# A change to a kernel

A Trainium2 kernel in raw Bass. Each change is traced through the code before it is run; then its result is given, and at the end why.

## The inputs

The reference program's inputs, by name, type and shape:

~~~text
x: float32 [12500, 256]
src: int32 [200000]
dst: int32 [200000]
edge_weight: float32 [200000]
L0_gnn_W: float32 [2, 4, 256, 32]
L0_gnn_b: float32 [2, 4, 32]
L0_gnn_att: float32 [1, 4, 64]
L0_gnn_scale: float32 [2, 4, 32]
L0_gnn_offset: float32 [2, 4, 32]
L1_gnn_W_msg: float32 [512, 256]
L1_gnn_b_msg: float32 [256]
L1_gnn_W_upd: float32 [512, 256]
L1_gnn_b_upd: float32 [256]
L1_gnn_gamma: float32 [256]
L1_gnn_beta: float32 [256]
~~~

## The kernel

This version passes the check below. Parts that the changes do not touch are left out, as marked.

~~~python
import concourse.bass as bass
from concourse import mybir
from contextlib import ExitStack
f32 = mybir.dt.float32
i32 = mybir.dt.int32
bf16 = mybir.dt.bfloat16
ALU = mybir.AluOpType
ACT = mybir.ActivationFunctionType
AX = mybir.AxisListType
N = 12500
E = 200000
NT = 98
# ... lines 13 to 20 left out
NC = 13
NB = 100
LANES = 125
COLS = 16
CAP = 48
PW = 5 * CAP + 2
LROWS = 19
LC = LROWS * 128
ZROW = NT * LROWS
C_ID, C_IO, C_LT, C_PID, C_STEP, C_DUMP = 0, 128, 256, 384, 385, 398
CW = 399
AW = 12032
A_M = 3
A_ROW = A_M + 2
A_BIAS = A_ROW + 3 + 2 + 15 + 1
A_CNT = A_BIAS + 4
A_FLAG = A_CNT + 2
# ... lines 38 to 45 stand in the diff
U_KEYS = {"u0": 4, "u1": 3}
U_EDGE = {"u0": 12, "u1": 12}
U_ROOT = 2 + 16
U_NORM = 7 + U_ROOT
U_X1 = 11 + U_ROOT + U_NORM
U_MID = U_X1 + 2
U_FIN = 5 + 2 * U_NORM
FIRSTS = [(2, c0, min(c0 + 4, NC)) for c0 in range(0, NC, 4)]
TABS = [(kind, c0, min(c0 + 4, NC)) for kind in range(2) for c0 in range(0, NC, 4)]
SHARED = {"b_" + n: ("s_" + m, NB) for n, m in (("hs", "oh"), ("me", "pr"), ("mm", "rk"), ("rc", "L"), ("rv", "F"), ("s2", "O"), ("sc", "lb"),
                                                ("sq", "ev"), ("var", "e2"), ("xc", "eq"), ("z", "or"), ("y", "pay"))}
SHARED.update({"d_xt" + g: ("a_xt" + g, 16 * (13 if g == "0" else 12)) for g in "012"})
# ... lines 58 to 96 left out
def sorting(e, body):
    for j in range(NB + 3):
        body(j, j % 4, j // 4, j < NP)
def uses(i, g, d, u):
    return i + ((g - d) // u + 1)
# ... lines 102 to 107 left out
def gnn(nc, x, xT, src, dst, srcB, dstB, ewB, dst0, W0, b0, att, scale, offset, Wm, bm, Wu, bu, gam, bet, cst, out):
    ctx = ExitStack()
    with ctx:
# ... lines 111 to 113 left out
        def S(name):
            name = SHARED[name][0] if name in SHARED else name
            if name not in sems:
                sems[name] = ctx.enter_context(nc.semaphore("q_" + name))
            return sems[name]
        def base(name):
            return SHARED[name][1] if name in SHARED else 0
        def waitn(e, name, v):
            if not isinstance(v, int) or v > 0:
                e.wait_ge(S(name), v + base(name))
        def dram(name, shape, dt=f32):
            return nc.dram_tensor(name, shape, dt).ap()
        srcT = dram("d_src", (CROWS, 128), i32)
        dstT = dram("d_dst", (CROWS, 128), i32)
        d_tile = dram("d_tile", (NC, 128), i32)
# ... lines 129 to 131 left out
        runs_l = d_l.rearrange("(a b c) -> a b c", b=CAP, c=2)
# ... lines 133 to 141 left out
        big = sb("big", [128, NT + 1, 256])
        tabE = sb("tabE", [128, NGT, 2, 4])
        tabD = sb("tabD", [128, NGT, 4], i32)
        tabN = sb("tabN", [128, NGT, 4])
        tabS = sb("tabS", [128, NGT, 4], i32)
# ... lines 147 to 150 left out
        trow = sb("trow", [NC, 128], i32)
        trowE = sb("trowE", [NC, 128], i32)
        zer = sb("zer", [128, 256])
        flg = sb("flg", [128, 1], i32)
# ... lines 155 to 171 left out
            def take(*shape):
                n = 1
                for s in shape:
                    n *= s
                v = buf[:, at[0]:at[0] + n]
                at[0] += n
                assert at[0] <= buf.shape[1], at[0]
                if len(shape) == 1:
                    return v
                names = "abcd"[:len(shape)]
                return v.rearrange(f"p ({' '.join(names)}) -> p {' '.join(names)}",
                                   **{k: s for k, s in zip(names, shape)})
            return take
        PS = [ctx.enter_context(nc.psum_tensor(f"ps{i}", [128, 512], f32)) for i in range(8)]
        s_const, s_w, s_pad, s_tab, s_dl = (S(n) for n in ("const", "w", "pad", "tab", "dl"))
        s_A = S("A")
        s_Ap, s_At, s_tl = (S(n) for n in ("Ap", "At", "tl"))
# ... lines 189 to 193 left out
        def q2(ap):
            return ap.rearrange("p (a b) -> p a b", a=2)
        def b16(v):
            return v.bitcast(bf16)
        def grid(v, n):
            return v.rearrange("p (a b) -> p a b", b=n)
        take = carve(big[:, :, :].rearrange("p a b -> p (a b)"))
        dst_i = take(1600).bitcast(i32)
        nxt_i = take(1600).bitcast(i32)
        row_i = take(1600).bitcast(i32)
        junk = take(1600)
        junk2 = take(1600)
        brow = take(3, 256)
        bpart = take(3, 256)
        brem = take(3, 256)
        bsum = take(3, 256)
        bbf = take(3, 128).bitcast(bf16)
        gS = take(NC, 128)
        gD = take(NC, 128)
        g13, h13 = (v[:, 0:NC * NT].rearrange("p (a b) -> p a b", a=NC) for v in (junk, junk2))
# ... lines 214 to 220 stand in the diff
        ngb = b16(take(64))
        ltb = b16(take(64))
        take = carve(flat)
        OHS = [b16(take((NT * COLS + 32) // 2)) for _ in range(4)]
        LB = [b16(take(NT // 2)) for _ in range(2)]
        PR = [grid(b16(take(NT * COLS // 2)), NT) for _ in range(2)]
        EQ = [grid(b16(take(120)), COLS - 1) for _ in range(2)]
        RK = grid(b16(take(COLS)), 2)
        OHR = grid(b16(take(CAP * COLS // 2)), CAP)
        PAY = [grid(b16(take(COLS * PW // 2)), PW) for _ in range(2)]
        EV = [take(5 * CAP + 1) for _ in range(2)]
        TK = [take(2 * CAP) for _ in range(2)]
        REC = [take(2 * CAP) for _ in range(4)]
        def ohs(v):
            return v[:, 0:NT * COLS].rearrange("p (c n) -> p c n", n=NT)
        def twos(v):
            return v.rearrange("p c (n t) -> p c n t", t=2)
        take = carve(A)
        padi = take(128).bitcast(i32)
        cnt = take(100)
        before = take(100)
        diag = take(100)
        thr, first, rows, part, lower, flag, wide = (take(1) for _ in range(7))
        ri = take(1).bitcast(i32)
        st, fi, la, nf, bA, bB, dC = (take(100) for _ in range(7))
        st_i, fi_i, la_i, le_i = (take(100).bitcast(i32) for _ in range(4))
        tS, cS, tfl = (take(NC) for _ in range(3))
# ... lines 248 to 261 stand in the diff
        UN = take(2, 128)
        srB = take(1600).bitcast(i32)
        dsB = take(1600).bitcast(i32)
        wB = take(1600)
        take = carve(A, top)
        gR = take(NC, 256)
        wi = take(NS).bitcast(i32)
        sli = take(NS).bitcast(i32)
        gE = take(NC * NT).rearrange("p (a b) -> p a b", a=NC)
        hE = take(NC * NT).rearrange("p (a b) -> p a b", a=NC)
        take = carve(A)
        OH = [take(4, 128) for _ in range(2)]
# ... lines 274 to 283 left out
        def FS(j):
            return q2(PS[1 + j % 2][:, 0:256])
# ... lines 286 to 290 left out
        take = carve(A)
# ... lines 292 to 294 left out
        take = carve(tabE[:, :, :, :].rearrange("p a b c -> p (a b c)"))
# ... lines 296 to 307 left out
        take = carve(big[:, :, :].rearrange("p a b -> p (a b)"))
        uS = take(1600).bitcast(i32)
        uD = take(1600).bitcast(i32)
        uW = take(1600)
        ukf, uct, ufl, udk, uwc = (take(1) for _ in range(5))
        uki, uk2, uix = (take(1).bitcast(i32) for _ in range(3))
# ... lines 314 to 319 left out
        v6 = take(4).bitcast(i32)
        def pair(t, j):
            return t[bass.ds(j * 256, 256), :].rearrange("(b p) c -> p b c", p=128)
# ... lines 323 to 326 left out
        def bc2(ap):
            return ap.unsqueeze(1).to_broadcast([128, 2, ap.shape[1]])
# ... lines 329 to 336 left out
        def done(j, last, lag=0):
            return isinstance(j, int) and not 0 <= j - lag < last
# ... lines 339 to 358 left out
        def _(e):
# ... lines 360 to 364 left out
            e.dma_start(srB[0:LANES, :], srcB).then_inc(S("s_in"), 16)
            e.dma_start(dsB[0:LANES, :], dstB).then_inc(S("s_in"), 16)
            e.dma_start(wB[0:LANES, :], ewB).then_inc(S("s_in"), 16)
# ... lines 368 to 372 left out
            for t, q in ((srcT, zer[:, 0:128].bitcast(i32)), (dstT, padi)):
                e.dma_start(t[1562:1563, 64:128], q[0:1, 0:64]).then_inc(s_tab, 16)
                e.dma_start(t[1563:1664, :], q[0:101, :]).then_inc(s_tab, 16)
            e.dma_start(rows_l[0:14 * 128, :].rearrange("(b p) c -> p b c", p=128),
                        zer[:, :].unsqueeze(1).to_broadcast([128, 14, 256])).then_inc(S("s_lz"), 16)
# ... lines 378 to 390 left out
            e.dma_start(scb[:, :], scale.rearrange("(a o) h d -> a (o h d)", a=1).to_broadcast([128, 256])).then_inc(s_w, 16)
# ... lines 392 to 394 left out
            def loadt(p, buf, j, g):
# ... lines 396 to 399 left out
                else:
                    e.dma_start(buf[g % 4], xT.rearrange("(k p) n -> p k n", p=128)[:, :, bass.ds(j * 256, 256)])\
# ... lines 402 to 410 left out
            def load(j, g, i):
# ... lines 412 to 414 left out
                if q >= 0:
                    waitn(e, "a_gm", q + 1)
                    e.dma_start(pair(d_t, q), TS[q % 4]).then_inc(S(f"a_ts{q % 4}"), 16)
# ... lines 418 to 489 left out
        def _(e):
# ... lines 491 to 494 left out
            e.indirect_dma_start(out=row_i[0:NT + 1, :], out_offset=None, in_=dst.rearrange("(p c) -> p c", p=125),
                                 in_offset=bass.IndirectOffsetOnAxis(ap=ri[0:NT + 1, :], axis=0)).then_inc(S("Ar"), 16)
            e.wait_ge(s_tab, 16 * 8)
            e.wait_ge(s_A, A_CHUNK)
            for k, (t, d) in enumerate(((dstF, gD.bitcast(i32)), (srcF, gS.bitcast(i32)))):
                for cc in range(NC):
                    e.indirect_dma_start(out=d[:, cc, :], out_offset=None, in_=t,
                                         in_offset=bass.IndirectOffsetOnAxis(ap=cI[:, cc:cc + 1], axis=1)).then_inc(S(f"Ag{k}"), 16)
            e.wait_ge(s_w, 16 * 13)
            e.wait_ge(S("s_prep"), S_PREP)
            e.wait_ge(S("s_lz"), 32)
            def sort(j, g, i, a):
                h = g % 2
                if not done(j, NB, 3):
                    q = 1 - h
# ... lines 510 to 525 stand in the diff
                                         in_=rec, in_offset=None).then_inc(S("s_sc"), 16)
            sorting(e, sort)
            e.wait_ge(S("s_sc"), 16 * NB)
            for g in range(4):
                e.wait_ge(S(f"a_ts{g}"), 16 * (13 if g == 0 else 12))
            e.wait_ge(S("tb"), T_CHUNK)
            for cc in range(NC):
                e.indirect_dma_start(out=gR[:, cc, :], out_offset=None, in_=rows_l,
                                     in_offset=bass.IndirectOffsetOnAxis(ap=cIe[:, cc:cc + 1], axis=0)).then_inc(S("tg"), 16)
            e.wait_ge(S("tb"), T_DONE)
            e.wait_ge(s_tl, 64)
            def gath0(j, g, i):
                waitn(e, "e_d", j - 3)
                for k in range(4):
                    e.indirect_dma_start(out=GB[g][:, k, :], out_offset=None, in_=d_t,
                                         in_offset=bass.IndirectOffsetOnAxis(ap=tabD[:, j, k:k + 1], axis=0)).then_inc(S(f"e_g{g}"), 16)
# ... lines 542 to 546 left out
            def gath(j, g, i):
                waitn(e, "f_ag", 2 * (j - 7))
                for k in range(4):
                    e.indirect_dma_start(out=G1[j % 8][:, k, :], out_offset=None, in_=d_p,
                                         in_offset=bass.IndirectOffsetOnAxis(ap=tabS[:, j, k:k + 1], axis=0)).then_inc(S(f"f_g{j % 8}"), 16)
            drive(e, NG, 4, gath)
            finished(e)
            def slow():
                e.dma_start(uS[0:LANES, :], srcB).then_inc(S("u_l"), 16)
                e.dma_start(uD[0:LANES, :], dstB).then_inc(S("u_l"), 16)
                e.dma_start(uW[0:LANES, :], ewB).then_inc(S("u_l"), 16)
                e.dma_start(wm[:, :, 0:256], Wm[0:256, :].rearrange("(k p) n -> p k n", p=128)).then_inc(S("u_l"), 16)
                e.dma_start(wm[:, :, 256:512], Wm[256:512, :].rearrange("(k p) n -> p k n", p=128)).then_inc(S("u_l"), 16)
                e.dma_start(scb[:, :], scale.rearrange("(a o) h d -> a (o h d)", a=1).to_broadcast([128, 256])).then_inc(S("u_l"), 16)
                def clear(j, g, i):
                    for a in (acc0, acc1):
                        e.dma_start(a[bass.ds(j * 128, 128), :], zer[:, :]).then_inc(S("u_z"), 16)
                looped(e, NT + 1, clear)
                e.wait_ge(S("u_z"), 32 * (NT + 1))
                def edges(name, tables, acc):
                    def one(j, g, i):
                        waitn(e, name + "v", j * U_EDGE[name] + U_KEYS[name])
                        go(e)
                        for t, k, o in tables:
                            e.indirect_dma_start(out=o[0:LANES, :], out_offset=None, in_=t,
                                                 in_offset=bass.IndirectOffsetOnAxis(ap=k[0:LANES, :], axis=0)).then_inc(S(name + "g"), 16)
                        waitn(e, name + "v", j * U_EDGE[name] + U_EDGE[name])
                        go(e)
                        e.indirect_dma_start(out=acc, out_offset=bass.IndirectOffsetOnAxis(ap=uix[0:LANES, :], axis=0),
                                             in_=uO[0:LANES, :], in_offset=None, compute_op=ALU.add).then_inc(S(name + "s"), 16)
# ... lines 577 to 579 left out
                def middle(j, g, i):
# ... lines 581 to 583 left out
                    e.dma_start(vA, acc0[bass.ds(j * 128, 128), :]).then_inc(S("u_m"), 16)
                    e.dma_start(vX, d_xp[bass.ds(j * 128, 128), :]).then_inc(S("u_m"), 16)
                    waitn(e, "umv", j * U_MID + U_X1)
                    go(e)
                    e.dma_start(d_x1[bass.ds(j * 128, 128), :], vN).then_inc(S("u_s"), 16)
                    waitn(e, "umv", j * U_MID + U_MID)
                    go(e)
                    e.dma_start(d_p[bass.ds(j * 128, 128), :], vPQ[:, 0:256]).then_inc(S("u_s"), 16)
                    e.dma_start(d_q[bass.ds(j * 128, 128), :], vPQ[:, 256:512]).then_inc(S("u_s"), 16)
# ... lines 593 to 597 left out
                def final(j, g, i):
# ... lines 599 to 601 left out
                    e.dma_start(vA, acc1[bass.ds(j * 128, 128), :]).then_inc(S("u_m"), 16)
                    e.dma_start(vX, d_x1[bass.ds(j * 128, 128), :]).then_inc(S("u_m"), 16)
# ... lines 604 to 607 left out
                    else:
                        e.dma_start(out[bass.ds(j * 128, 128), :], vN).then_inc(S("u_o"), 16)
# ... lines 610 to 613 left out
        def _(e):
            e.wait_ge(s_pad, 3)
            for n, (kind, c0, c1) in enumerate(TABS + FIRSTS):
                e.wait_ge(s_Ap, n + 3)
                v = PS[n % 2][:, 0:(c1 - c0) * 128].rearrange("p (a b) -> p a b", b=4)
                if kind == 0:
                    e.activation(tabN[:, c0 * 32:c1 * 32, :], v, ACT.Copy, scale=-1.0).then_inc(s_At, 1)
                elif kind == 1:
                    e.activation(tabS[:, c0 * 32:c1 * 32, :], v, ACT.Copy).then_inc(s_At, 1)
                else:
                    e.activation(tabK[:, c0 * 32:c1 * 32, :], v, ACT.Copy).then_inc(s_At, 1)
            def sort(j, g, i, a):
                h = g % 2
                if not done(j, NB):
                    waitn(e, "s_L", j + 1)
                    waitn(e, "s_pr", j - 1)
                    e.activation(LB[h][0:LANES, :], PS[h][0:LANES, 0:NT], ACT.Copy).then_inc(S("s_lb"), 1)
                    waitn(e, "s_F", j - 1)
# ... lines 632 to 646 stand in the diff
                    waitn(e, "a_lk", q + 1)
                    for b in range(2):
                        for d in range(4):
# ... lines 650 to 657 stand in the diff
            for n, (kind, c0, c1) in enumerate(TABS):
                e.wait_ge(S("tp"), n + 2)
                v = PS[n % 2][:, 0:(c1 - c0) * 128]
                if kind == 0:
                    e.activation(wi[:, c0 * 128:c1 * 128], v, ACT.Copy).then_inc(S("ta"), 1)
                else:
                    e.activation(tabE[:, c0 * 32:c1 * 32, 1, :], v.rearrange("p (a b) -> p a b", b=4), ACT.Copy).then_inc(S("ta"), 1)
            e.wait_ge(S("tb"), T_DONE)
            e.activation(iotaP, iota, ACT.Copy).then_inc(S("e_io"), 1)
            def edge0(j, g, i):
                if not done(j, NG, 1):
                    q = (g - 1) % 4
                    waitn(e, f"e_g{q}", 64 * uses(i, g, 1, 4))
                    for k in range(4):
                        a = e.activation(GB[q][:, k, :], GB[q][:, k, :], ACT.Copy, scale=tabE[:, j - 1, 1, k:k + 1])
                    a.then_inc(S("e_sw"), 1)
            def own(j, o):
                if o == 1:
                    waitn(e, "d_mm", j + 1)
                    e.activation(FS(j), FS(j), ACT.Relu).then_inc(S("d_re"), 1)
# ... lines 678 to 684 left out
            def node(p, o):
# ... lines 686 to 695 left out
                if o == 12:
# ... lines 697 to 699 left out
                    for b in range(2):
                        e.activation(XN[:, b, :], X1[p % 2][:, b, :], ACT.Identity,
                                     bias=sb2(p, 104 + b, 1), scale=sb2(p, 102 + b, 1)).then_inc(S("b_nm"), 1)
                if o == 14:
                    waitn(e, "b_mm", 3 * p)
                    waitn(e, "b_tr", p + 1)
                    e.activation(XT1, q4(PS[3][:, :]), ACT.Copy).then_inc(S("b_xt"), 1)
                if o == 16:
                    waitn(e, "b_s4", 16 * p)
                    waitn(e, "b_mm", 3 * p + 1)
                    e.activation(PB, q2(PS[3][:, :]), ACT.Copy).then_inc(S("b_pq"), 1)
                if o == 18:
                    waitn(e, "b_mm", 3 * p + 2)
                    e.activation(big[:, 2 * p + 1:2 * p + 3, :], q2(PS[3][:, :]), ACT.Copy).then_inc(S("b_pq"), 1)
                if o == 20:
                    waitn(e, "b_s3", 16 * (p + 1))
                    waitn(e, "b_mm", 3 * p + 3)
                    e.activation(PB, q2(PS[3][:, :]), ACT.Copy).then_inc(S("b_pq"), 1)
# ... lines 718 to 725 left out
            def onehot(j):
                waitn(e, "f_ag", 2 * (j - 3))
                for k in range(4):
                    s = e.activation(OH1[j % 4][:, k, :], iota, ACT.Square, bias=tabN[:, j, k:k + 1])
                s.then_inc(S("f_sq"), 1)
                waitn(e, "f_sq", j + 1)
                e.activation(OH1[j % 4], OH1[j % 4], ACT.Relu, scale=-1.0, bias=1.0).then_inc(S("f_oh"), 1)
            onehot(0)
            def node1(p, o):
                u = UH[p % 3]
                if o == 1:
                    waitn(e, "g_mm", p)
                    waitn(e, "g_tr", p + 1)
                    for b in range(2):
                        a = e.activation(AT[:, 2 * b:2 * b + 2, :], q4(PG[:, :])[:, 2 * b:2 * b + 2, :], ACT.Copy,
                                         scale=has[:, 2 * p + b:2 * p + b + 1])
                    a.then_inc(S("g_at"), 1)
                if o == 4:
                    waitn(e, "g_h", p + 1)
                    e.activation(u, u, ACT.Relu).then_inc(S("g_re"), 1)
# ... lines 746 to 748 left out
                if o == 9:
                    waitn(e, "g_a1", 2 * (p + 1))
                    waitn(e, "g_rn", p + 1)
                    for b in range(2):
                        e.activation(u[:, b, :], u[:, b, :], ACT.Identity,
                                     bias=sm(p, 104 + b, 1), scale=sm(p, 102 + b, 1)).then_inc(S("g_n1"), 1)
# ... lines 755 to 757 left out
                if o == 16:
                    waitn(e, "g_rm", p + 1)
                    for b in range(2):
                        e.activation(u[:, b, :], u[:, b, :], ACT.Identity,
                                     bias=sm(p, 54 + b, 1), scale=sm(p, 52 + b, 1)).then_inc(S("g_n2"), 1)
            for g in range(F_END):
                if g + 1 < NG:
                    onehot(g + 1)
                if g < NG:
                    waitn(e, "f_m", 2 * (g + 1))
                    e.activation(G1[g % 8], G1[g % 8], ACT.Relu).then_inc(S("f_re"), 1)
# ... lines 769 to 771 left out
        def _(e):
# ... lines 773 to 789 left out
            def bias(o, n):
# ... lines 791 to 795 left out
            e.wait_ge(S("s_prep"), S_PREP)
            e.wait_ge(s_At, len(TABS + FIRSTS))
            def sort(j, g, i, a):
                h = g % 2
                if not done(j, NB):
                    waitn(e, "s_lb", j - 1)
                    t = tfp[0:LANES, j * COLS:j * COLS + COLS, 0]
                    b15 = [LANES, COLS, COLS - 1]
                    o = grid(PS[h][:, 256:496], COLS - 1)
                    e.matmul(o, idb[0:LANES, :], t[:, 0:COLS - 1].unsqueeze(1).to_broadcast(b15), start=True, stop=False)
                    e.matmul(o, ngb[0:LANES, :], t.unsqueeze(2).to_broadcast(b15), start=False, stop=False)
                    e.matmul(o, idb[0:LANES, :], msk[0:LANES], start=False, stop=True)
                    waitn(e, "s_oh", j + 1)
                    for k in range(COLS):
                        m = e.matmul(PS[h][:, 0:NT], ltb[0:LANES, :], OHS[g][0:LANES, k * NT:(k + 1) * NT],
                                     start=(k == 0), stop=(k == COLS - 1))
                    m.then_inc(S("s_L"), 1)
                if not done(j, NB, 1):
                    q = 1 - h
# ... lines 815 to 826 stand in the diff
                    for b in range(2):
                        m = half(PS[6 + h][:, b * 128:(b + 1) * 128], XT0[g], b, 128, 0)
                    m.then_inc(S("a_mm"), 1)
                if not done(j, NB, 2):
                    waitn(e, "s_ev", j - 3)
                    waitn(e, "s_pay", j - 1)
                    for k in range(COLS):
                        m = e.matmul(PS[4 + h][:, 0:5 * CAP + 1], OHS[(g - 2) % 4][0:LANES, k * NT:k * NT + 128],
                                     PAY[h][0:LANES, k, 0:5 * CAP + 1],
                                     start=(k == 0), stop=(k == COLS - 1))
                    m.then_inc(S("s_O"), 1)
            sorting(e, sort)
            e.wait_ge(S("tb"), T_CNT)
            e.matmul(PS[6][:, 0:NT + 1], ones[0:NT, :], dg[0:NT, 0:NT + 1], start=True, stop=True).then_inc(S("tp"), 1)
            e.wait_ge(S("tg"), 16 * NC)
# ... lines 842 to 856 left out
            def node(p, o):
# ... lines 858 to 865 left out
                if o in (15, 17, 19):
# ... lines 867 to 869 left out
                    for b in range(2):
# ... lines 871 to 874 left out
                        if n != 1:
                            m = bias(v, 1 + n // 2)
                    m.then_inc(S("b_mm"), 1)
            def edge0(j, g, i):
                if not done(j, NG, 1):
# ... lines 880 to 938 left out
            def slow():
                def edges(name):
                    def one(j, g, i):
                        waitn(e, name + "v", j * U_EDGE[name] + 1)
                        e.transpose(PS[0][0:LANES, 0:LANES], ukf[0:LANES, :].to_broadcast([LANES, LANES]), ident[0:LANES, 0:LANES])\
                         .then_inc(S(name + "p"), 1)
                        waitn(e, name + "v", j * U_EDGE[name] + U_EDGE[name] - 1)
                        e.matmul(PS[1][0:LANES, 0:256], uE[0:LANES, 0:LANES], uM[0:LANES, :], start=True, stop=True)\
# ... lines 947 to 950 left out
                def middle(j, g, i):
# ... lines 952 to 958 left out
                    bias(PS[3][:, 0:256], 1).then_inc(S("ump"), 1)
# ... lines 960 to 962 left out
                def final(j, g, i):
# ... lines 964 to 972 left out
                    bias(PS[5][:, 0:256], 2).then_inc(S("ufp"), 1)
# ... lines 974 to 976 left out
        def _(e):
# ... lines 978 to 992 left out
            m = [0]
            def P1(ins):
                m[0] += 1
                ins.then_inc(S("s_prep"), 1)
                e.wait_ge(S("s_prep"), m[0])
            L = slice(0, LANES)
            P1(e.tensor_copy(ltb, ltri))
            P1(e.tensor_copy(idb, ident))
            P1(e.tensor_scalar(ngb, ident, -1.0, None, ALU.mult))
            P1(e.tensor_copy(iotaB, iota))
            b15 = [128, COLS, COLS - 1]
            P1(e.tensor_tensor(msk, iota[:, 0:COLS - 1].unsqueeze(1).to_broadcast(b15),
# ... lines 1005 to 1013 stand in the diff
            def doubled(v):
# ... lines 1015 to 1031 stand in the diff
            e.wait_ge(s_w, 16 * 13)
            A1(e.memset(onesb[:, :], 1.0))
            A1(e.memset(bsum[0:3], 0.0))
            for k in range(3):
                A1(e.tensor_copy(bbf[0:3], brow[0:3]))
                A1(e.tensor_copy(bpart[0:3], bbf[0:3]))
                A1(e.tensor_tensor(brow[0:3], brow[0:3], bpart[0:3], ALU.subtract))
                A1(e.tensor_scalar(brem[0:3], bpart[0:3], c[0:3, C_ID + k:C_ID + k + 1], None, ALU.mult))
                A1(e.tensor_tensor(bsum[0:3], bsum[0:3], brem[0:3], ALU.add))
            A1(e.tensor_copy(b3[:, :, :], bsum[0:3]))
            assert n[0] == A_BIAS
            e.wait_ge(S("Ar"), 16)
            A1(e.tensor_copy(junk2[0:NT + 1, :], row_i[0:NT + 1, :]))
            A1(e.tensor_scalar(junk[0:NT + 1, :], junk2[0:NT + 1, :], thr[0:NT + 1, :], 0.0, ALU.is_lt, ALU.add,
# ... lines 1046 to 1053 left out
            A1(e.tensor_tensor(dC[:, 0:NT], st[:, 1:NT + 1], st[:, 0:NT], ALU.subtract))
# ... lines 1055 to 1068 left out
            A1(e.tensor_tensor(dC[:, 1:NT], fi[:, 1:NT], fi[:, 0:NT - 1], ALU.subtract))
            b13 = [128, NC, NT - 1]
            A1(e.tensor_tensor(g13[:, :, 0:NT - 1], a[:, 1:NT].unsqueeze(1).to_broadcast(b13),
                               c[:, C_STEP:C_STEP + NC].unsqueeze(2).to_broadcast(b13), ALU.is_le))
            A1(e.tensor_tensor(h13[:, :, 0:NT - 1], g13[:, :, 0:NT - 1], dC[:, 1:NT].unsqueeze(1).to_broadcast(b13), ALU.mult))
            A1(e.tensor_reduce(tS, g13[:, :, 0:NT - 1], AX.X, ALU.add))
            A1(e.tensor_reduce(cS, h13[:, :, 0:NT - 1], AX.X, ALU.add))
            A1(e.tensor_copy(tI, tS))
            A1(e.scalar_tensor_tensor(tfl, c[:, C_STEP:C_STEP + NC], 128.0, cS, ALU.mult, ALU.add))
# ... lines 1078 to 1081 left out
            b98 = [128, NC, NT]
            A1(e.tensor_tensor(g13, a[:, 0:NT].unsqueeze(1).to_broadcast(b98),
                               c[:, C_STEP:C_STEP + NC].unsqueeze(2).to_broadcast(b98), ALU.is_equal))
            A1(e.tensor_reduce(nf[:, 0:NC], g13, AX.X, ALU.max))
            A1(e.tensor_scalar(nf[:, 0:NC], nf[:, 0:NC], -1.0, 1.0, ALU.mult, ALU.add))
# ... lines 1087 to 1089 left out
            A1(e.tensor_reduce(ovF, fsl[:, 0:NT], AX.X, ALU.max))
            A1(e.tensor_scalar(ovF, ovF, 0.0, None, ALU.is_gt))
            A1(e.tensor_scalar(tfl, tS, 128.0, None, ALU.mult))
            e.wait_ge(S("Ag0"), 16 * NC)
            A1(e.tensor_tensor(gD, gD.bitcast(i32), tfl.unsqueeze(2).to_broadcast([128, NC, 128]), ALU.subtract))
            assert n[0] == A_LOC
            e.wait_ge(S("Ag1"), 16 * NC)
            A1(e.tensor_copy(gS, gS.bitcast(i32)))
            for h in range(2):
                P1(e.memset(PAY[h][:, :, 5 * CAP:PW], 1.0))
            for g in range(4):
                P1(e.memset(OHS[g][:, NT * COLS:], 0.0))
# ... lines 1102 to 1146 stand in the diff
                    e.scalar_tensor_tensor(sm(q, 16, 8), sm(q, 0, 8), 0.2, sm(q, 0, 8), ALU.mult, ALU.max).then_inc(S("a_lk"), 1)
            sorting(e, sort)
            m = [0]
            def T1(ins):
                m[0] += 1
# ... lines 1152 to 1158 stand in the diff
            T1(e.tensor_copy(nrow[B], nri[B]))
            T1(e.tensor_tensor(ovA[B], run[B], lim[B], ALU.is_gt))
            T1(e.scalar_tensor_tensor(dg[B, NT:NT + 1], cm[B], float(CAP), ovA[B], ALU.is_gt, ALU.add))
            T1(e.tensor_scalar(dg[B, 0:NT], c[B, C_ID:C_ID + NT], nrow[B], None, ALU.mult))
            assert m[0] == T_CNT
            e.wait_ge(S("tp"), 1)
            T1(e.tensor_copy(nsr[:, 0:NT + 1], PS[6][:, 0:NT + 1]))
            T1(e.tensor_tensor(flg[:, :], nsr[:, NT:NT + 1], st[:, NT + 1:NT + 2], ALU.add))
            T1(e.tensor_copy(bA[:, 0:NT], nsr[:, 0:NT]))
            a, b = bA, bB
            for k in range(7):
                d = 1 << k
                T1(e.tensor_copy(b[:, 0:d], a[:, 0:d]))
                T1(e.tensor_tensor(b[:, d:NT], a[:, d:NT], a[:, 0:NT - d], ALU.add))
                a, b = b, a
            T1(e.tensor_scalar(dC[:, 0:NT], nsr[:, 0:NT], -1.0, float(LROWS), ALU.mult, ALU.add))
            T1(e.tensor_tensor(gE[:, :, 0:NT - 1], a[:, 0:NT - 1].unsqueeze(1).to_broadcast(b13),
                               c[:, C_STEP:C_STEP + NC].unsqueeze(2).to_broadcast(b13), ALU.is_le))
            T1(e.tensor_tensor(hE[:, :, 0:NT - 1], gE[:, :, 0:NT - 1], dC[:, 0:NT - 1].unsqueeze(1).to_broadcast(b13), ALU.mult))
            T1(e.tensor_reduce(tSe, gE[:, :, 0:NT - 1], AX.X, ALU.add))
            T1(e.tensor_copy(tIe, tSe))
            assert m[0] == T_TILE
            T1(e.tensor_reduce(cSe, hE[:, :, 0:NT - 1], AX.X, ALU.add))
            T1(e.tensor_tensor(tfe, cSe, c[:, C_STEP:C_STEP + NC], ALU.add))
            T1(e.tensor_scalar(cIe, tfe, 0.0, float(ZROW), ALU.max, ALU.min))
            assert m[0] == T_CHUNK
            T1(e.tensor_scalar(fsl[:, 0:NT], c[:, C_IO:C_IO + NT], -16.5, -27.5, ALU.mult, ALU.add))
            T1(e.tensor_tensor(fsl[:, 0:NT], fsl[:, 0:NT], a[:, 0:NT], ALU.add))
            T1(e.tensor_reduce(ovE, fsl[:, 0:NT], AX.X, ALU.max))
            T1(e.tensor_scalar(ovE, ovE, 0.0, None, ALU.is_gt))
            T1(e.tensor_tensor(flg[:, :], flg[:, :], ovE, ALU.add))
            T1(e.tensor_tensor(flg[:, :], flg[:, :], ovF, ALU.add))
            e.wait_ge(S("ta"), len(TABS))
            T1(e.tensor_scalar(sli, wi, 14, None, ALU.arith_shift_right))
            T1(e.tensor_scalar(tabE[:, :, 0, :], sli.rearrange("p (a b) -> p a b", b=4), -1.0, None, ALU.add))
            T1(e.tensor_scalar(wi, wi, 16383, None, ALU.bitwise_and))
            T1(e.tensor_scalar(tabD[:, :, :], wi.rearrange("p (a b) -> p a b", b=4), float(NROW - 1), None, ALU.min))
# ... lines 1196 to 1200 left out
            def edge0(j, g, i):
                p2 = not done(j, NG, 2)
# ... lines 1203 to 1206 left out
                if not done(j, NG):
                    e.tensor_tensor(OH[g % 2], iotaP.unsqueeze(1).to_broadcast(b4),
                                    tabE[:, j, 0, :].unsqueeze(2).to_broadcast(b4), ALU.is_equal).then_inc(S("e_oh"), 1)
# ... lines 1210 to 1215 left out
            def own(j, o):
                if o == 2:
# ... lines 1218 to 1220 left out
                    e.tensor_reduce(bh(so(j, 32, 8)), h4(FS(j)), AX.X, ALU.add).then_inc(S("d_hs"), 1)
                    waitn(e, "d_u", j + 1)
                    e.tensor_reduce(bh(so(j, 0, 8)), h4(US), AX.X, ALU.add).then_inc(S("d_ar"), 1)
# ... lines 1224 to 1228 left out
                if o == 4:
# ... lines 1230 to 1232 left out
                    e.tensor_tensor(h4(FS(j)), h4(FS(j)), bh(sm(j % 2, 40, 8)).unsqueeze(3).to_broadcast(hb), ALU.subtract)\
                     .then_inc(S("d_xc"), 1)
                if o == 6:
                    waitn(e, "d_s2", j + 1)
                    e.tensor_reduce(bh(so(j, 48, 8)), h4(SQ0), AX.X, ALU.add).then_inc(S("d_rv"), 1)
                    waitn(e, "d_rv", j + 1)
                    e.tensor_scalar(sm(j % 2, 56, 8), so(j, 48, 8), 1.0 / 32, 1e-9, ALU.mult, ALU.add).then_inc(S("d_var"), 1)
                if o == 8:
# ... lines 1241 to 1243 left out
                    e.tensor_tensor(h4(FS(j)), h4(FS(j)), bh(sm(j % 2, 72, 8)).unsqueeze(3).to_broadcast(hb), ALU.mult).then_inc(S("d_z"), 1)
# ... lines 1245 to 1254 left out
            def node(p, o):
                acc = big[:, 2 * p + 1:2 * p + 3, :]
                if o == 0:
# ... lines 1258 to 1260 left out
                    e.tensor_tensor(h4(YB), h4(acc[:, :, 0:128]), ats[:, 2 * p:2 * p + 2, :].unsqueeze(3).to_broadcast(hb), ALU.mult)\
# ... lines 1262 to 1265 left out
                if o == 1:
                    waitn(e, "b_v", p + 1)
                    e.tensor_reduce(bh(sb2(p, 32, 8)), h4(VV), AX.X, ALU.add).then_inc(S("b_hs"), 1)
                if o == 2:
# ... lines 1270 to 1273 left out
                    e.tensor_tensor(h4(XC1), h4(VV), bh(sb2(p, 40, 8)).unsqueeze(3).to_broadcast(hb), ALU.subtract).then_inc(S("b_xc"), 1)
                if o == 4:
                    waitn(e, "b_s2", p + 1)
                    e.tensor_reduce(bh(sb2(p, 48, 8)), h4(SQ1), AX.X, ALU.add).then_inc(S("b_rv"), 1)
                    waitn(e, "b_rv", p + 1)
                    e.tensor_scalar(sb2(p, 56, 8), sb2(p, 48, 8), 1.0 / 32, 1e-9, ALU.mult, ALU.add).then_inc(S("b_var"), 1)
                if o == 6:
# ... lines 1281 to 1284 left out
                    e.tensor_tensor(h4(Z1), h4(XC1), bh(sb2(p, 72, 8)).unsqueeze(3).to_broadcast(hb), ALU.mult).then_inc(S("b_z"), 1)
# ... lines 1286 to 1342 left out
            def message(j):
                if j < NG:
                    waitn(e, f"f_g{j % 8}", 64 * (j // 8 + 1))
                    for h in range(2):
                        waitn(e, "f_qe", 2 * j + h + 1)
                        v = G1[j % 8][:, 2 * h:2 * h + 2, :]
                        e.tensor_tensor(v, v, q2(turn(2 * j + h, QB)[:, :]), ALU.add).then_inc(S("f_m"), 1)
            def node1(p, o):
                u = UH[p % 3]
                if o == 3:
                    waitn(e, f"g_in{p % 3}", 16 * (p // 3 + 1))
                    waitn(e, "g_mm", p + 1)
                    e.tensor_tensor(u, u, q2(PG[:, :]), ALU.add).then_inc(S("g_h"), 1)
# ... lines 1356 to 1398 left out
            def slow():
# ... lines 1400 to 1408 left out
                def rsqrt(U, v, y, t):
                    U(e.tensor_scalar(t.bitcast(i32), v.bitcast(i32), 1, None, ALU.arith_shift_right))
                    U(e.tensor_scalar(y.bitcast(i32), t.bitcast(i32), -1.0, 1597463007.0, ALU.mult, ALU.add))
# ... lines 1412 to 1416 left out
                def norm(U, buf, to, n, eps):
# ... lines 1418 to 1421 left out
                    def wide(v):
                        return v[:, 0:n].unsqueeze(2).to_broadcast(b)
                    U(e.tensor_reduce(v1[:, 0:n], heads(buf), AX.X, ALU.add))
                    U(e.tensor_scalar(v1[:, 0:n], v1[:, 0:n], 1.0 / w, None, ALU.mult))
                    U(e.tensor_tensor(heads(vC), heads(buf), wide(v1), ALU.subtract))
                    U(e.tensor_tensor(vS, vC, vC, ALU.mult))
                    U(e.tensor_reduce(v2[:, 0:n], heads(vS), AX.X, ALU.add))
# ... lines 1429 to 1431 left out
                def edges(name, key, other):
                    def one(j, g, i):
# ... lines 1434 to 1436 left out
                        U(e.tensor_copy(ukf[L], key[L, bass.ds(j, 1)]))
                        U(e.tensor_copy(uki[L], key[L, bass.ds(j, 1)]))
                        U(e.tensor_copy(uk2[L], other[L, bass.ds(j, 1)]))
                        if name == "u0":
                            U(e.tensor_copy(uwc[L], uW[L, bass.ds(j, 1)]))
# ... lines 1442 to 1444 left out
                        U(e.tensor_tensor(uE[L, 0:LANES], PS[0][L, 0:LANES], ukf[L].to_broadcast([LANES, LANES]), ALU.is_equal))
                        U(e.tensor_tensor(uL[L, 0:LANES], uE[L, 0:LANES], c[L, C_LT:C_LT + LANES], ALU.mult))
                        U(e.tensor_reduce(uct[L], uL[L, 0:LANES], AX.X, ALU.add))
                        U(e.tensor_tensor(udk[L], c[L, C_DUMP:C_DUMP + 1], ukf[L], ALU.subtract))
                        U(e.scalar_tensor_tensor(ufl[L], uct[L], 0.5, udk[L], ALU.is_gt, ALU.mult))
                        U(e.tensor_tensor(uix[L], ufl[L], ukf[L], ALU.add))
                        waitn(e, name + "g", (16 if name == "u0" else 32) * (j + 1))
                        go(e)
                        if name == "u0":
                            U(e.tensor_scalar(uM[L], uG[L], uwc[L], None, ALU.mult))
                        else:
                            U(e.tensor_tensor(uM[L], uG[L], uQ[L], ALU.add))
                            U(e.tensor_scalar(uM[L], uM[L], 0.0, None, ALU.max))
                        waitn(e, name + "p", 2 * j + 2)
                        go(e)
                        U(e.tensor_copy(uO[L], PS[1][L, 0:256]))
# ... lines 1461 to 1463 left out
                def middle(j, g, i):
# ... lines 1465 to 1470 left out
                    U(e.tensor_tensor(h1(vY), h1(vA[:, 0:128]),
                                      ats[:, bass.ds(j, 1), :].rearrange("p a h -> p (a h)").unsqueeze(2).to_broadcast(hd), ALU.mult))
# ... lines 1473 to 1546 left out
~~~

## The check

Each version is built for the chip and then run in the instruction-level simulator with its race detector on. The run must end, and the outputs must be finite and agree with the reference within bounds. A version can fail by a data race, a semaphore race, a deadlock, NaN or inf, wrong values, a read of memory that it has not written, or a refusal by the build. The simulator fills memory that was never written with NaN and refuses most reads of bytes that still belong to an earlier tile.

## Change 1, to the kernel above

~~~diff
--- before.py
+++ after.py
@@ -38,8 +38,8 @@
 A_TILE = A_FLAG + 8 + 14 + 2 + 4 + 1
 A_CHUNK = A_TILE + 4
 A_LOC = A_CHUNK + 10
-S_PREP = 10 + 13 + 6
-T_CNT = 7
+S_PREP = 9 + 13 + 6
+T_CNT = 9
 T_TILE = T_CNT + 3 + 14 + 5
 T_CHUNK = T_TILE + 3
 T_DONE = T_CHUNK + 10
@@ -214,7 +214,7 @@
         flat = big[:, :, :].rearrange("p a b -> p (a b)")
         take = carve(flat, 8000 + 3456 + 2 * NC * 128)
         tfp = grid(b16(take(1600)), 2)
-        payp = b16(take(8000)).rearrange("p (a c t) -> p a c t", a=5, t=2)
+        payp = b16(take(8000)).rearrange("p (c a t) -> p c a t", a=5, t=2)
         iotaB = b16(take(64))
         msk = grid(b16(take(120)), COLS - 1)
         idb = b16(take(64))
@@ -248,14 +248,16 @@
         cI, tI = (take(NC).bitcast(i32) for _ in range(2))
         dbi = take(100).bitcast(i32)
         dbase = take(100)
-        run, lim, tl, cm, ncnt, nrow, ovA, ovE, ovF = (take(1) for _ in range(9))
+        lim, tl, cm, ncnt, nrow, ovA, ovE, ovF, over = (take(1) for _ in range(9))
         offi = [take(1).bitcast(i32) for _ in range(4)]
         nci = take(1).bitcast(i32)
         nri = take(1).bitcast(i32)
         dg, nsr, fsl = (take(100) for _ in range(3))
         tSe, cSe, tfe = (take(NC) for _ in range(3))
         cIe, tIe = (take(NC).bitcast(i32) for _ in range(2))
-        top = 128 + 100 * 19 + 8 + 9 + 6 + NC * 10
+        ends = take(NB + 1)
+        made = take(NB)
+        top = 128 + 100 * 19 + 8 + 9 + 6 + NC * 10 + 2 * NB + 1
         take = carve(A, top)
         XT0 = [take(2, 256) for _ in range(4)]
         TS = [take(2, 256) for _ in range(4)]
@@ -510,16 +512,12 @@
                     ev, tk, rec = EV[q][0:NT], TK[q][0:NT], REC[(g - 3) % 4][0:NT]
                     waitn(e, "s_ev", j - 2)
                     e.tensor_tensor(tk, ev[:, 0:2 * CAP], ev[:, 2 * CAP:4 * CAP], ALU.add).then_inc(S("s_k0"), 1)
-                    e.tensor_scalar(offi[(g - 3) % 4][0:NT, :], run[0:NT, :], lim[0:NT, :], None, ALU.min).then_inc(S("s_k1"), 1)
-                    e.tensor_scalar(cm[0:NT, :], cm[0:NT, :], ev[:, 5 * CAP:5 * CAP + 1], None, ALU.max).then_inc(S("s_k1"), 1)
-                    waitn(e, "s_k1", (j - 3) * 3 + 1)
-                    e.tensor_tensor(run[0:NT, :], run[0:NT, :], ev[:, 5 * CAP:5 * CAP + 1], ALU.add).then_inc(S("s_k1"), 1)
                     waitn(e, "s_k0", j - 2)
                     both = rec.rearrange("p (r k) -> p r k", k=2)
                     e.tensor_tensor(both[:, :, 1], tk[:, CAP:2 * CAP], ev[:, 4 * CAP:5 * CAP], ALU.add).then_inc(S("s_k2"), 1)
                     e.tensor_tensor(both[:, :, 0], tk[:, 0:CAP], dbase[0:NT, bass.ds(j - 3, 1)].to_broadcast([NT, CAP]), ALU.add)\
                      .then_inc(S("s_k2"), 1)
-                    waitn(e, "s_k1", (j - 2) * 3)
+                    waitn(e, "s_of", j - 2)
                     waitn(e, "s_k2", (j - 2) * 2)
                     waitn(e, "s_sc", (j - 3) * 16)
                     e.indirect_dma_start(out=runs_l, out_offset=bass.IndirectOffsetOnAxis(ap=offi[(g - 3) % 4][0:NT, :], axis=1),
@@ -632,15 +630,6 @@
                     e.activation(EQ[h][0:LANES], grid(PS[h][0:LANES, 256:496], COLS - 1), ACT.Square).then_inc(S("s_e2"), 1)
                     waitn(e, "s_e2", j + 1)
                     e.activation(EQ[h][0:LANES], EQ[h][0:LANES], ACT.Relu, scale=-1.0, bias=1.0).then_inc(S("s_eq"), 1)
-                if a:
-                    waitn(e, f"a_ts{g}", 16 * uses(i, g, 4, 4))
-                    waitn(e, "a_mm", j + 1)
-                    e.activation(TS[g % 4][:, :, 0:128], q2(PS[6 + h][:, 0:256]), ACT.Relu).then_inc(S("a_re"), 1)
-                if not done(j, NB, 2):
-                    waitn(e, "s_k1", (j - 3) * 3)
-                    waitn(e, "s_k2", (j - 3) * 2)
-                    waitn(e, "s_O", j - 1)
-                    e.activation(EV[h][0:NT, :], PS[4 + h][0:NT, 0:5 * CAP + 1], ACT.Copy).then_inc(S("s_ev"), 1)
                 q = j - 2
                 if 0 <= q < NP:
                     waitn(e, "a_re", q + 1)
@@ -650,8 +639,27 @@
                             v = e.activation(TS[q % 4][:, b, 128 + 32 * d:160 + 32 * d], TS[q % 4][:, b, 32 * d:32 * d + 32], ACT.Copy,
                                              scale=sm(q, 16 + 4 * b + d, 1))
                     v.then_inc(S("a_gm"), 1)
+                if a:
+                    waitn(e, f"a_ts{g}", 16 * uses(i, g, 4, 4))
+                    waitn(e, "a_mm", j + 1)
+                    e.activation(TS[g % 4][:, :, 0:128], q2(PS[6 + h][:, 0:256]), ACT.Relu).then_inc(S("a_re"), 1)
+                if not done(j, NB, 2):
+                    waitn(e, "s_run", q)
+                    waitn(e, "s_of", q)
+                    e.activation(over[0:NT, :], ends[0:NT, q:q + 1], ACT.Relu, scale=-1.0, bias=lim[0:NT, :]).then_inc(S("s_ov"), 1)
+                    waitn(e, "s_k0", q - 1)
+                    waitn(e, "s_k2", (q - 1) * 2)
+                    waitn(e, "s_O", q + 1)
+                    e.activation(EV[h][0:NT, :], PS[4 + h][0:NT, 0:5 * CAP + 1], ACT.Copy).then_inc(S("s_ev"), 1)
+                    waitn(e, "s_ov", q + 1)
+                    waitn(e, "s_sc", 16 * (q - 3))
+                    e.activation(offi[q % 4][0:NT, :], over[0:NT, :], ACT.Identity, scale=-1.0, bias=lim[0:NT, :]).then_inc(S("s_of"), 1)
+                    waitn(e, "s_ev", q + 1)
+                    e.activation(ends[0:NT, q + 1:q + 2], EV[h][0:NT, 5 * CAP:5 * CAP + 1], ACT.Identity,
+                                 bias=ends[0:NT, q:q + 1]).then_inc(S("s_run"), 1)
             sorting(e, sort)
             e.wait_ge(S("s_sc"), 16 * NB)
+            e.wait_ge(S("s_run"), NB)
             e.wait_ge(S("lc"), 16)
             for t0 in range(0, NT + 1, 11):
                 e.activation(big[:, t0:t0 + 11, :], zer[:, :].unsqueeze(1).to_broadcast([128, 11, 256]), ACT.Copy).then_inc(S("e_z"), 1)
@@ -815,12 +823,13 @@
                     waitn(e, "s_rk", j - 2)
                     waitn(e, "s_eq", j)
                     waitn(e, "s_pr", j)
-                    o = PS[2 + q][:, 0:15 * COLS]
-                    e.matmul(o, idb[0:LANES, :], EQ[q][0:LANES], start=True, stop=False)
-                    for k in range(6):
-                        e.matmul(o, idb[0:LANES, :], PR[q][0:LANES, :, 15 * k:15 * k + 15], start=False, stop=False)
-                    e.matmul(grid(o, 15)[:, :, 0:NT - 90], idb[0:LANES, :], PR[q][0:LANES, :, 90:NT], start=False, stop=True)\
-                     .then_inc(S("s_F"), 1)
+                    o = grid(PS[2 + q][:, 0:7 * COLS], 7)
+                    e.matmul(o, idb[0:LANES, :], EQ[q][0:LANES, :, 0:7], start=True, stop=False)
+                    e.matmul(o, idb[0:LANES, :], EQ[q][0:LANES, :, 7:14], start=False, stop=False)
+                    e.matmul(o[:, :, 0:1], idb[0:LANES, :], EQ[q][0:LANES, :, 14:15], start=False, stop=False)
+                    for k in range(NT // 7):
+                        m = e.matmul(o, idb[0:LANES, :], PR[q][0:LANES, :, 7 * k:7 * k + 7], start=False, stop=(k == NT // 7 - 1))
+                    m.then_inc(S("s_F"), 1)
                 if a:
                     waitn(e, "a_re", j - 1)
                     waitn(e, f"a_xt{g}", 16 * uses(i, g, 0, 4))
@@ -1005,9 +1014,8 @@
                                iota[:, 0:COLS].unsqueeze(2).to_broadcast(b15), ALU.is_ge))
             P1(e.tensor_scalar(msk, msk, 1000.0, None, ALU.mult))
             P1(e.tensor_scalar(tl, c[:, C_PID:C_PID + 1], float(LC), None, ALU.mult))
-            P1(e.tensor_copy(run, tl))
+            P1(e.tensor_copy(ends[:, 0:1], tl))
             P1(e.tensor_scalar(lim, tl, float(LC - CAP), None, ALU.add))
-            P1(e.memset(cm, 0.0))
             e.wait_ge(S("s_in"), 64)
             P1(e.tensor_scalar(junk[L].bitcast(i32), srB[L], 7, None, ALU.arith_shift_right))
             b2t = [LANES, NB * COLS, 2]
@@ -1015,17 +1023,17 @@
                 return v.unsqueeze(2).to_broadcast(b2t)
             P1(e.tensor_copy(tfp[L], doubled(junk[L].bitcast(i32))))
             P1(e.tensor_scalar(junk[L].bitcast(i32), srB[L], 127, None, ALU.bitwise_and))
-            P1(e.tensor_scalar(payp[L, 0], doubled(junk[L].bitcast(i32)), 1.0, 16384.0, ALU.add, ALU.mult))
+            P1(e.tensor_scalar(payp[L, :, 0], doubled(junk[L].bitcast(i32)), 1.0, 16384.0, ALU.add, ALU.mult))
             P1(e.tensor_copy(dbase, dbi))
             b100 = [LANES, NB, COLS]
             P1(e.tensor_tensor(grid(junk2[L], COLS), grid(dsB[L], COLS), dbase[L].unsqueeze(2).to_broadcast(b100), ALU.subtract))
-            P1(e.tensor_copy(payp[L, 2], doubled(junk2[L])))
+            P1(e.tensor_copy(payp[L, :, 2], doubled(junk2[L])))
             P1(e.tensor_scalar(junk[L], junk2[L], 255.0, 0.0, ALU.is_gt, ALU.add, accum_out=wide[L]))
-            P1(e.tensor_copy(payp[L, 1], doubled(wB[L])))
-            P1(e.tensor_tensor(junk[L], wB[L], payp[L, 1, :, 0], ALU.subtract))
-            P1(e.tensor_copy(payp[L, 3], doubled(junk[L])))
-            P1(e.tensor_tensor(junk2[L], junk[L], payp[L, 3, :, 0], ALU.subtract))
-            P1(e.tensor_copy(payp[L, 4], doubled(junk2[L])))
+            P1(e.tensor_copy(payp[L, :, 1], doubled(wB[L])))
+            P1(e.tensor_tensor(junk[L], wB[L], payp[L, :, 1, 0], ALU.subtract))
+            P1(e.tensor_copy(payp[L, :, 3], doubled(junk[L])))
+            P1(e.tensor_tensor(junk2[L], junk[L], payp[L, :, 3, 0], ALU.subtract))
+            P1(e.tensor_copy(payp[L, :, 4], doubled(junk2[L])))
             A1(e.tensor_tensor(junk[0:125, :], dst_i[0:125, :], nxt_i[0:125, :], ALU.is_gt))
             A1(e.tensor_reduce(flag[0:125, :], junk[0:125, :], AX.X, ALU.add))
             A1(e.tensor_tensor(flag[0:125, :], flag[0:125, :], wide[0:125, :], ALU.add))
@@ -1102,45 +1110,46 @@
             assert m[0] == S_PREP
             def sort(j, g, i, a):
                 h = g % 2
+                q = j - 1
+                f = TS[q % 4][:, :, 0:128]
+                if not done(j, NB, 2):
+                    waitn(e, "s_or", j - 2)
+                    waitn(e, "s_F", j - 1)
+                    with nc.allow_low_precision("counts below 256"):
+                        e.tensor_reduce(RK[L], grid(PS[2 + h][L, 0:7 * COLS], 7).unsqueeze(2).to_broadcast([LANES, COLS, 2, 7]),
+                                        AX.X, ALU.add)\
+                         .then_inc(S("s_rk"), 1)
                 if not done(j, NB):
                     waitn(e, "s_O", j - 3)
                     b49 = [LANES, COLS, NT // 2, 2]
                     e.tensor_tensor(twos(ohs(OHS[g][L])), iotaB[L, 0:NT].rearrange("p (n t) -> p n t", t=2).unsqueeze(1).to_broadcast(b49),
                                     tfp[L, bass.ds(j * COLS, COLS), :].unsqueeze(2).to_broadcast(b49), ALU.is_equal).then_inc(S("s_oh"), 1)
-                if not done(j, NB, 1):
-                    waitn(e, "s_F", j - 2)
-                    waitn(e, "s_lb", j)
-                    e.tensor_tensor(PR[1 - h][L], ohs(OHS[(g - 1) % 4][L]),
-                                    LB[1 - h][L, :].unsqueeze(1).to_broadcast([LANES, COLS, NT]), ALU.mult).then_inc(S("s_pr"), 1)
-                q = j - 1
                 if 0 <= q < NP:
-                    f = TS[q % 4][:, :, 0:128]
                     waitn(e, "a_ar", q)
                     waitn(e, "a_re", q + 1)
                     e.tensor_tensor(UN, f, bc2(attb[:, 128:256]), ALU.mult).then_inc(S("a_u"), 1)
                 if not done(j, NB, 2):
-                    waitn(e, "s_or", j - 2)
-                    waitn(e, "s_F", j - 1)
-                    with nc.allow_low_precision("counts below 256"):
-                        e.tensor_reduce(RK[L], grid(PS[2 + h][L, 0:15 * COLS], 15).unsqueeze(2).to_broadcast([LANES, COLS, 2, 15]),
-                                        AX.X, ALU.add)\
-                         .then_inc(S("s_rk"), 1)
                     waitn(e, "s_pay", j - 2)
                     waitn(e, "s_rk", j - 1)
                     b24 = [LANES, COLS, CAP // 2, 2]
                     e.tensor_tensor(twos(OHR[L]), iotaB[L, 0:CAP].rearrange("p (n t) -> p n t", t=2).unsqueeze(1).to_broadcast(b24),
                                     RK[L].unsqueeze(2).to_broadcast(b24), ALU.is_equal)\
                      .then_inc(S("s_or"), 1)
+                if not done(j, NB, 1):
+                    waitn(e, "s_F", j - 2)
+                    waitn(e, "s_lb", j)
+                    e.tensor_tensor(PR[1 - h][L], ohs(OHS[(g - 1) % 4][L]),
+                                    LB[1 - h][L, :].unsqueeze(1).to_broadcast([LANES, COLS, NT]), ALU.mult).then_inc(S("s_pr"), 1)
                 if 0 <= q < NP:
                     waitn(e, "a_u", q + 1)
                     e.tensor_reduce(bh(sm(q, 0, 8)), h4(UN), AX.X, ALU.add).then_inc(S("a_ar"), 1)
                 if not done(j, NB, 2):
                     waitn(e, "s_O", j - 3)
                     waitn(e, "s_or", j - 1)
-                    for k in range(5):
-                        p = e.tensor_tensor(twos(PAY[h][L, :, k * CAP:(k + 1) * CAP]), twos(OHR[L]),
-                                            payp[L, k, bass.ds((j - 2) * COLS, COLS), :].unsqueeze(2).to_broadcast(b24), ALU.mult)
-                    p.then_inc(S("s_pay"), 1)
+                    b5 = [LANES, COLS, 5, CAP // 2, 2]
+                    e.tensor_tensor(PAY[h][L, :, 0:5 * CAP].rearrange("p c (a n t) -> p c a n t", a=5, t=2),
+                                    twos(OHR[L]).unsqueeze(2).to_broadcast(b5),
+                                    payp[L, bass.ds((j - 2) * COLS, COLS)].unsqueeze(3).to_broadcast(b5), ALU.mult).then_inc(S("s_pay"), 1)
                 if 0 <= q < NP:
                     waitn(e, "a_gm", q - 3)
                     waitn(e, "a_ar", q + 1)
@@ -1152,7 +1161,10 @@
                 ins.then_inc(S("tb"), 1)
                 e.wait_ge(S("tb"), m[0])
             B = slice(0, NT)
-            e.wait_ge(S("s_k1"), 3 * NB)
+            e.wait_ge(S("s_run"), NB)
+            run = ends[:, NB:NB + 1]
+            T1(e.tensor_tensor(made[B], ends[B, 1:NB + 1], ends[B, 0:NB], ALU.subtract))
+            T1(e.tensor_reduce(cm[B], made[B], AX.X, ALU.max))
             T1(e.tensor_tensor(ncnt[B], run[B], tl[B], ALU.subtract))
             T1(e.tensor_scalar(nci[B], ncnt[B], 127.0, None, ALU.add))
             T1(e.tensor_scalar(nri[B], nci[B], 7, None, ALU.arith_shift_right))
~~~

### Trace

1. The diff in order.
 - Constants: S_PREP 29 to 28, T_CNT 7 to 9.
 - `payp` goes from (a c t) to (c a t).
 - A region: `run` goes; `over`, `ends` (101) and `made` (100) come; `top` grows by 201.
 - Pool sort: the three `s_k1` instructions go; the scatter waits `s_of`.
 - ScalarE sort: the `a_gm` block moves ahead of `a_re`; `over`, `offi` and `ends` are computed with `s_ov`, `s_of`, `s_run`; a tail wait is added.
 - TensorE: the F group in PS[2+q] is 7 wide instead of 15.
 - VectorE prep: `ends[:, 0:1]` replaces `run`, the `cm` memset goes, `payp` is indexed anew.
 - VectorE sort: reordered, RK over 7 columns, PAY as one instruction.
 - VectorE tail: `made` and `cm` from `ends`.

2. Counts. The `run` copy becomes the `ends` copy and `memset(cm, 0.0)` disappears, so prep has one P1 fewer: 28 = 9+13+6. T1 before `assert m[0] == T_CNT` held ncnt, nci, nri, nrow, ovA and two dg writes, 7; made and cm give 9. T_TILE, T_CHUNK and T_DONE follow T_CNT.

3. Space in A. `top` = 128+1900+8+9+6+130+201 = 2382. The nine singles stay nine (`run` out, `over` in), and 101+100 matches 2·NB+1. After it come XT0 2048, TS 2048, UN 256 and 4800 for srB, dsB, wB: 11534 of 12032. The second carve, with wi and sli of 1664 each (wi is cut by c0*128 up to 13*128), is 2382+3328+3328+2548 = 11586. Both fit.

4. `payp`. 16000 bf16 split with a=5, t=2 give c=1600. `payp[L, :, 0]` is [125,1600,2], the shape of `doubled(...)`; `payp[L, :, 1, 0]` is [125,1600] against `wB[L]`. Components 0 to 4 are all written before the sort, as before.

5. Is the single PAY multiply legal, with b5 = [125,16,5,24,2]? The Trainium skill's page on DVE scalar operands names a tensor-tensor layout of three 3-D patterns, and b5 has four free dims. Strides: the output has c 242, then a 48, n 2, t 1, which is one run of 240, so two dims. OHR has c 48, a 0 and a run of 48: three dims. `payp` has c 10, a 2, n 0, t 1; since 10 = 5·2, c and a fold into 80 steps of 2, so three dims. Each operand is expressible in three; under the old order c and a would not have folded. That the builder folds them is not printed, so a residue of risk stays. Values: PAY column a·48+n is OHR[n] times payp a, as the loop over k gave.

6. F group. `o` is [128,16,7], 112 columns of one bank. EQ's 15 columns go as 0:7, 7:14 and 14:15 (into column 0); PR's 98 go as 14 pieces of 7. The first matmul has start=True over all 112 columns, the last has stop=True. RK sums 7 per group, so the total equals the old 15-wide sum. RK reads PS[2+h] after `s_F` ≥ j-1; TensorE overwrites PS[2+q] for chunk j-1 after `s_rk` ≥ j-2, which covers chunk j-3. Closed.

7. Values of the new ScalarE chain. over = relu(lim − ends[q]); offi = lim − over = min(ends[q], lim), the old `ALU.min`. ends[q+1] = ends[q] + EV count. Numbers are integers below about 240000, exact in fp32. An int32 ScalarE output already occurs with `tabS`. cm as the maximum of differences equals the old running maximum, and run = ends[:, 100] equals tl plus all counts.

8. Does ScalarE read ends[:,0] and lim before they exist? At j=2, q=0, `waitn` with 0 emits nothing. ScalarE has passed `s_L` ≥ 1 at j=0, and TensorE begins its sort only after `s_prep` ≥ S_PREP. Ordered through TensorE.

9. Same-engine hazards on ScalarE. At q=5: `over` waits `s_run` 5 (ends[5] written by q=4) and `s_of` 5 (old `over` read). `offi[1]` waits `s_ov` 6 and `s_sc` 32, which is the completion of scatters 0 and 1; slot 1 was last used by chunk 1. Each scatter is issued only after `s_sc` shows all earlier ones, so the count is not mixed. The ends activation waits `s_ev` 6. EV[1] was last read by Pool for chunk 3 (`s_k0` ≥ 4, `s_k2` ≥ 8 cover chunks 0 to 3) and by ScalarE for ends[4], covered by `s_run` 5. Every read after write has its semaphore.

10. Pool side. At j, chunk j-3: EV by `s_ev` ≥ j-2, `offi[(g-3)%4]` by `s_of` ≥ j-2; ScalarE writes `offi[q%4]` for the same chunk. The removed `s_k1` waits guarded run, cm and offi only; none is written by Pool now.

11. Can the reordering deadlock? VectorE at j: RK needs `s_F` j-1 (TensorE at j-1); OHS needs `s_O` j-3; UN needs `a_re` j (ScalarE at j-1); PR needs `s_lb` j (ScalarE at j-1). ScalarE at j-1 runs `a_gm` for q=j-3 first and needs `a_lk` j-2 from VectorE at j-2, then `a_mm` j from TensorE at j-1, which needs `s_pr` j-1 from VectorE at j-1. ScalarE's EV at j needs `s_O` j-1, from TensorE at j, with PAY from VectorE at j. All edges go back an iteration or run TensorE after VectorE, then ScalarE.

12. Ends of the loop: j=0 gives no RK, PR or EV; f indexes TS[3] without access. At j=101 RK and PAY take chunk 99, ScalarE q=99 writes ends[:,100]; Pool takes it at j=102 with `s_of` 100. No count is missed.

13. Other VectorE slots. OHS[g] waits `s_O` j-3, past chunk j-4's last reader. OHR waits `s_pay` j-2 and `s_rk` j-1; PAY[h] waits `s_O` j-3 and `s_or` j-1; PR waits `s_F` j-2. The moved blocks carry their waits.

14. Phase end. ScalarE zeroes `big` after `s_sc` 1600 and `s_run` 100, so its EV reads are over. VectorE reads `ends` after `s_run` 100. The `s_` semaphores shared with `b_` names keep NB increments each.

15. Forecast: a pass. The riskiest access is the five-dim PAY multiply, closed by the (c a t) layout that folds to three free dims; next is `offi` reuse, closed by `waitn(e, "s_sc", 16 * (q - 3))`. A build refusal of the multiply is the remaining possibility.

Verdict before the run: it passes the check (chance of passing: 80 in 100).

### Result

The version passed the check. It also gave the right result on a Trainium2 chip.

## Why change 1 passed

A near version failed with a data race:

~~~text
RaceCondition: Single-core race (core 0)
WRITE(big) without proper synchronization with prior op READ(big) which is Activation instruction #1153, but this WRITE is only synchronized with Activation instructions through #1152.
Prior Instruction I-16687 : ACT Activation wait:S[q_s_ev]>=100 out=[dt.float32@arena_set+2281:[[12032, 98], [1, 1]]] in=[dt.float32@big_set+9859:[[25344, 98], [1, 1]], dt.float32@arena_set+2280:[[12032, 98], [1, 1]], 1, 0] func=ActivationFunctionType.Identity  update:S[q_s_run]++1
[cut]
~~~

From that version to this one:

~~~diff
--- before.py
+++ after.py
@@ -660,4 +660,5 @@
             sorting(e, sort)
             e.wait_ge(S("s_sc"), 16 * NB)
+            e.wait_ge(S("s_run"), NB)
             e.wait_ge(S("lc"), 16)
             for t0 in range(0, NT + 1, 11):
~~~

The weakest place is where the sort ends and ScalarE clears `big`, which holds `EV`. Before the change the count column of `EV` was read by Pool, and each scatter waited `waitn(e, "s_k1", (j - 2) * 3)`, so `s_sc` at 16 * NB also proved those reads finished. The new count reader is ScalarE's `ends` activation, issued after the `offi` one. The scatter waits `s_of`, which the `offi` activation raises, so `s_sc` proves completion only up to that activation.

The near version stopped there. Its prior op I-16687 is the last `ends` activation: it waits `s_ev` at 100, reads `big` at 9859 (`EV[1]` starts at 9619, plus 240), reads `ends[99]` at arena 2280, writes 2281 and raises `s_run`. It is #1153, and the write is synchronized only through #1152, which fits the `offi` activation raising `s_of`. The message does not name the writer; likely it is the zeroing activation into `big[:, t0:t0 + 11, :]`.

`e.wait_ge(S("s_run"), NB)` closes the gap: `s_run` reaches 100 only when that read completes. The deciding rule, which the message fits: a write to bytes that an earlier compute instruction read needs a wait that shows that instruction complete, for example on its own increment or a later compute instruction's of the same engine, or an explicit drain. If the writer is the zeroing activation, that holds even on the same engine.

The trace in hindsight. The forecast was right. Step 14 decided it: "ScalarE zeroes `big` after `s_sc` 1600 and `s_run` 100, so its EV reads are over". It does not say that `s_sc` alone would stop one activation short, and step 15 ranks the PAY multiply and `offi` reuse as riskiest instead of this place.

Step 10 is false in "guarded run, cm and offi only": ScalarE's removed `waitn(e, "s_k1", (j - 3) * 3)` stood before the `EV` write and also guarded `EV`, whose count column Pool read. The new waits on `s_run` take that over, as step 9 shows.

The doubt of step 5 is settled: the build accepted the PAY multiply. Step 3's second total rests on `NS`, whose definition is left out.

To carry over. When a read of a reused buffer moves to another engine, check that the semaphore guarding the buffer's next overwrite is raised at or after the new last read; here the scatter's completion covered `s_of` but not the following `s_run` activation.
